# A change to a kernel

A Trainium2 kernel in raw Bass. Each change is traced through the code before it is run; then its result is given, and at the end why.

## The inputs

The reference program's inputs, by name, type and shape:

~~~text
x: float32 [96, 1024]
src: int32 [1632]
dst: int32 [1632]
edge_type_5: int32 [1632]
L0_gnn_edge_type_weights: float32 [4]
L0_gnn_wq: float32 [1024, 1024]
L0_gnn_bq: float32 [1024]
L0_gnn_wk: float32 [1024, 1024]
L0_gnn_bk: float32 [1024]
L0_gnn_wv: float32 [1024, 1024]
L0_gnn_bv: float32 [1024]
L0_gnn_wiq: float32 [1024, 1024]
L0_gnn_biq: float32 [1024]
L0_gnn_wik: float32 [1024, 1024]
L0_gnn_bik: float32 [1024]
L0_gnn_wiv: float32 [1024, 1024]
L0_gnn_biv: float32 [1024]
L0_gnn_wo: float32 [1024, 1024]
L0_gnn_bo: float32 [1024]
L1_gnn_W_self0: float32 [1024, 1024]
L1_gnn_W_neigh0: float32 [1024, 1024]
L1_gnn_b0: float32 [1024]
L1_gnn_W_self1: float32 [1024, 1024]
L1_gnn_W_neigh1: float32 [1024, 1024]
L1_gnn_b1: float32 [1024]
L2_gnn_W: float32 [1024, 1024]
L2_gnn_b: float32 [1024]
L3_gnn_W1: float32 [1024, 256]
L3_gnn_b1: float32 [256]
L3_gnn_W2: float32 [256, 1024]
L3_gnn_b2: float32 [1024]
~~~

## The kernel

This version passes the check below. Parts that the changes do not touch are left out, as marked.

~~~python
import concourse.bass as bass
from concourse import mybir
from contextlib import ExitStack
N, D, F = 96, 1024, 256
P = 128
KC = D // P
H, DH = 16, 64
NE, EC = 1632, 17
# ... lines 9 to 14 stand in the diff
TRI = 32768.0
UNITS, UNIT = 50, 2 * D
RAW, RING = 5, 10
DIRECT_UNITS = (20, 21, 22)
Q, K, V, Q2, K2, V2, O, SAGE0, SAGE1, GCN2, GCN3A, GCN3B = range(12)
# ... lines 20 to 28 stand in the diff
    count, out = [0] * 8, {}
    for t, (name, halves) in enumerate(EVENTS):
        for j in range(halves):
            b = 4 + 2 * (t % 2) + j
            count[b] += 1
            out[name, j] = (b, count[b])
    return out
FILL = bank_fills()
# ... lines 37 to 42 stand in the diff
for _name in ACT_HI:
    for _j in range(1 if _name == "gT" else 2):
        HI_COUNT[_name, _j] = len(HI_COUNT) + 1
def gnn_kernel(nc, x_in, weights, biases, edges, edge_w, out):
    f32, f32r, bf16, i32 = mybir.dt.float32, mybir.dt.float32r, mybir.dt.bfloat16, mybir.dt.int32
    ALU, ACT, AX = mybir.AluOpType, mybir.ActivationFunctionType, mybir.AxisListType
    ctx = ExitStack()
    with ctx:
        def sb(name, shape, dt=f32):
            return ctx.enter_context(nc.sbuf_tensor(name, shape, dt))
        def sem(name):
            return ctx.enter_context(nc.semaphore(name))
        raw = sb("raw", [P, RAW, 2, D])
        w_hi = sb("w_hi", [P, RING, D], f32r)
# ... lines 57 to 59 left out
        ev = sb("ev", [N, 2, D])
        a_hi = sb("a_hi", [P, 3, KC, N], f32r)
        a_lo = sb("a_lo", [P, 3, KC, N], f32r)
        vT = sb("vT", [P, KC, N])
        q2T = sb("q2T", [P, KC, N])
        k2T = sb("k2T", [P, KC, N])
        S = sb("S", [N, EC, N])
        PT = sb("PT", [N, EC, N])
        onehot = PT[:, :, :].rearrange("p c n -> p (c n)").bitcast(bf16).rearrange("p (k c n) -> p k c n", k=2, c=EC)
# ... lines 69 to 85 stand in the diff
        bcol = sb("bcol", [N, 12])
        edges_i = sb("edges_i", [N, 3, EC], i32)
        edges_f = sb("edges_f", [N, 3, EC])
        src, dst, typ = (edges_f[:, n, :] for n in range(3))
# ... lines 90 to 96 stand in the diff
        mterm = sb("mterm", [N, 3, N])
        mask = sb("mask", [N, N])
        ew = sb("ew", [N, 4])
        ews = sb("ews", [N, 4, 4])
        C = sb("C", [N, 2, N])
# ... lines 102 to 111 left out
        nmax = sb("nmax", [N, 2, H])
        rsum = sb("rsum", [N, 2, H])
        psum = [ctx.enter_context(nc.psum_tensor(f"bank{b}", [P, HB], f32)) for b in range(8)]
        x_loaded = [sem(f"x_loaded{j}") for j in range(2)]
        edges_loaded, biases_loaded, ew_loaded = sem("edges_loaded"), sem("biases_loaded"), sem("ew_loaded")
# ... lines 117 to 130 stand in the diff
        max_ready, exp_ready, probs_ready = sem("max_ready"), sem("exp_ready"), sem("probs_ready")
        pool_step, dve_step, act_step = sem("pool_step"), sem("dve_step"), sem("act_step")
        out_ready, stored = sem("out_ready"), sem("stored")
        def tcols(j):
            return slice(j * HC, (j + 1) * HC)
        def hcols(j):
            return slice(j * HB, (j + 1) * HB)
        def tview(b, rows=P, k=HC):
            return psum[b][0:rows, 0:k * N].rearrange("p (c n) -> p c n", n=N)
        block = ctx.enter_context(nc.Block())
        @block.sync
        def _(sp):
            for j in range(2):
                sp.dma_start(x[:, hcols(j)], x_in[:, hcols(j)]).then_inc(x_loaded[j], 16)
            def load(u, r):
                sp.dma_start(raw[:, r, :, :].rearrange("p c n -> p (c n)"), weights[u]).then_inc(raw_loaded[r], 16)
# ... lines 147 to 157 left out
        def _(pool):
            steps = [0]
            def step(ins):
                steps[0] += 1
                ins.then_inc(pool_step, 1)
                pool.wait_ge(pool_step, steps[0])
            g = nc.gpsimd
            step(g.memset(ident[:, :], 0.0))
# ... lines 166 to 182 stand in the diff
            step(g.tensor_copy(key[:, :], key_i[:, :]))
            pool.wait_ge(edges_loaded, 16)
            step(g.tensor_copy(edges_f[:, :, :], edges_i[:, :, :]))
            step(g.tensor_scalar(pair[:, :], src, float(N), 0.0, ALU.mult, ALU.add))
# ... lines 187 to 205 stand in the diff
            w = ews[:, 3, :]
            step(g.tensor_scalar(none, kind[:, :], 0.0, None, ALU.is_equal))
            step(g.tensor_tensor(on, none, ident[:, :], ALU.mult))
            step(g.tensor_tensor(off, none, on, ALU.subtract))
            step(g.tensor_scalar(off, off, NO_EDGE, 0.0, ALU.mult, ALU.add))
            step(g.tensor_scalar(on, on, w[:, 3:4], 0.0, ALU.mult, ALU.add))
            step(g.tensor_tensor(mask[:, :], off, on, ALU.add))
            for k, m in ((1, 3), (2, 0), (3, 1), (4, 2), (5, 3)):
                step(g.tensor_scalar(on, kind[:, :], float(k), w[:, m:m + 1], ALU.is_equal, ALU.mult))
# ... lines 215 to 220 left out
            g.tensor_tensor(A1T[:, :], C[:, 0, :], mdeg[:, 1, :], ALU.mult).then_inc(A1_ready, 1)
            pool.wait_ge(dis_ready, 1)
            for k, (cc, AT) in enumerate(((1, A2T), (0, A3T))):
                by = 1 - k
                step(g.tensor_tensor(atmp[:, 2 * k, :], C[:, cc, :], ident[:, :], ALU.add))
                step(g.tensor_tensor(atmp[:, 2 * k + 1, :], atmp[:, 2 * k, :], dis[:, 1, by * N:(by + 1) * N], ALU.mult))
                g.tensor_scalar(AT[:, :], atmp[:, 2 * k + 1, :], dis[:, 1, 2 * N + by:2 * N + by + 1], 0.0,
                                ALU.mult, ALU.add).then_inc(A23_ready, 1)
# ... lines 229 to 235 stand in the diff
                act.wait_ge(act_step, steps[0])
            def weights_hi(upto):
# ... lines 238 to 244 stand in the diff
                    a.activation(w_hi[:, s % RING, :], raw[:, u % RAW, c, :], ACT.Copy).then_inc(hi_ready, 1)
                    done[0] += 1
            def wait_full(key):
# ... lines 248 to 256 stand in the diff
                    a.activation(a_hi[:, slot, j * HC:j * HC + k, :], tview(b, k=k), ACT.Copy).then_inc(act_hi, 1)
            def transposed_out(name, j, tile):
                b = wait_full((name, j))
                a.activation(tile[:, tcols(j), :], tview(b), ACT.Copy).then_inc(drained[b], 1)
            def norm(layer):
                act.wait_ge(var_ready, layer + 1)
                a.activation(lnc[:, 0:1], mv[:, 1:2], ACT.Sqrt).then_inc(std_ready, 1)
                act.wait_ge(coef_ready, layer + 1)
                for j in range(2):
# ... lines 266 to 339 stand in the diff
            v = nc.vector
            steps, done = [0], [0]
            def step(ins):
                steps[0] += 1
                ins.then_inc(dve_step, 1)
                dve.wait_ge(dve_step, steps[0])
            def weights_lo(upto):
# ... lines 347 to 353 stand in the diff
            def wait_full(key):
                b, n = FILL[key]
                dve.wait_ge(full[b], n)
                return b
            def copy_out(i, j):
                b = wait_full((i, j))
                v.tensor_copy(ev[:, i % 2, hcols(j)], psum[b][0:N, :]).then_inc(drained[b], 1)
            def acts_lo(name, slot, halves=2, k=HC):
                for j in range(halves):
                    b, _ = FILL[name, j]
                    dve.wait_ge(act_hi, HI_COUNT[name, j])
                    v.tensor_tensor(a_lo[:, slot, j * HC:j * HC + k, :], tview(b, k=k),
                                    a_hi[:, slot, j * HC:j * HC + k, :].bitcast(f32), ALU.subtract)\
                        .then_inc(drained[b], 1)
            def transposed_out(name, j, tile):
                b = wait_full((name, j))
                v.tensor_copy(tile[:, tcols(j), :], tview(b)).then_inc(drained[b], 1)
            def residual(i):
                for j in range(2):
                    b = wait_full((i, j))
                    v.tensor_tensor(x[:, hcols(j)], psum[b][0:N, :], x[:, hcols(j)], ALU.add).then_inc(drained[b], 1)
                    dve.wait_ge(drained[b], FILL[i, j][1])
# ... lines 376 to 378 left out
                    else:
                        ins.then_inc(dve_step, 1)
                        steps[0] += 1
            def norm(layer):
                step(v.bn_aggr(mv[:, :], stats[:, :, :].rearrange("p a b -> p (a b)")))
                v.tensor_scalar(mv[:, 1:2], mv[:, 1:2], LN_EPS, None, ALU.add).then_inc(var_ready, 1)
                dve.wait_ge(std_ready, layer + 1)
# ... lines 386 to 467 stand in the diff
                b = wait_full((name, p % 2))
                heads = slice(4 * p, 4 * p + 4)
                v.scalar_tensor_tensor(S[:, heads, :], tview(b, N), SCALE,
                                       mask[:, :].unsqueeze(1).to_broadcast([N, 4, N]), ALU.mult, ALU.add)\
                    .then_inc(drained[b], 1)
                dve.wait_ge(drained[b], FILL[name, p % 2][1])
# ... lines 474 to 518 stand in the diff
            for j in range(2):
                b = wait_full((GCN3B, j))
                v.tensor_tensor(x[:, hcols(j)], psum[b][0:N, :], x[:, hcols(j)], ALU.add).then_inc(out_ready, 1)
        @block.tensor
        def _(pe):
            t = nc.tensor
            owed = [False]
            def refill(key):
                b, n = FILL[key]
                if n > 1:
                    pe.wait_ge(drained[b], n - 1)
                return b
            def wait_drained(key):
                b, n = FILL[key]
                pe.wait_ge(drained[b], n)
            def bias(i):
# ... lines 535 to 550 stand in the diff
                        wait_drained((ready, k // HC))
                    g = 2 * (FIRST_UNIT[i] + first) + k
                    u = g // 2
                    final = last and k == KC - 1
                    if u in DIRECT_UNITS:
                        pe.wait_ge(raw_loaded[u % RAW], 16 * (u // RAW + 1))
                        for j in range(2):
                            ins = t.matmul(psum[FILL[i, j][0]][0:N, :], vT[:, k, :], raw[:, u % RAW, g % 2, hcols(j)],
                                           start=False, stop=False)
                        ins.then_inc(raw_used[u % RAW], 1)
                        continue
                    s = PLACE[g]
                    r = s % RING
                    wait_split(g)
                    hi, lo = a_hi[:, slot, k, :], a_lo[:, slot, k, :]
                    order = ([(j, n) for j in range(2) for n in range(3)] if final else
                             [(0, 0), (1, 0), (0, 1), (1, 1), (0, 2), (1, 2)])
                    for j, n in order:
                        lhs, rhs = ((hi, w_hi), (hi, w_lo), (lo, w_hi))[n]
                        b = FILL[i, j][0]
                        ins = t.matmul(psum[b][0:N, :], lhs, rhs[:, r, hcols(j)], start=False, stop=final and n == 2)
                        if final and n == 2:
                            ins.then_inc(full[b], 1)
                    if final:
                        owed[0] = True
                    else:
                        ins.then_inc(ring_free, 1)
# ... lines 578 to 580 left out
            def transpose(name, tile, j):
# ... lines 582 to 585 left out
                ins.then_inc(full[b], 1)
            def aggregate(name, tile, AT, halves=2, k=HC):
                for j in range(halves):
# ... lines 589 to 593 left out
                    ins.then_inc(full[b], 1)
            def transpose_result(name, i):
                for j in range(2):
                    wait_drained((i, j))
                    transpose(name, ev[:, i % 2, :], j)
            def compare_pairs(name, p):
                c0, c1 = PIECES[p]
                b = refill((name, p % 2))
                o = psum[b][0:N, 0:(c1 - c0) * N]
                t.matmul(o, ones[:, :], diag[:, c0:c1, :].rearrange("p c n -> p (c n)"), start=True, stop=False)
                t.matmul(o.rearrange("p (c n) -> p c n", n=N), ident_b[:, :],
                         tri_b[:, :].unsqueeze(1).to_broadcast([N, c1 - c0, N]), start=False, stop=True)\
                    .then_inc(full[b], 1)
            def pair_keys(name, p):
                c0, c1 = PIECES[p]
                b = refill((name, p % 2))
                for c in range(c0, c1):
# ... lines 611 to 669 stand in the diff
            product(V2, 0, "vT", begin=1, end=2, last=False)
            for e in range(2):
                wait_drained(("q2T", e))
                wait_drained(("k2T", e))
                for j in range(2):
                    b = refill((f"scores{e}", j))
                    for c in range(HC):
                        rows, kk = slice(DH * j, DH * j + DH), HC * e + c
                        ins = t.matmul(psum[b][0:N, c * N:(c + 1) * N], q2T[rows, kk, :], k2T[rows, kk, :],
                                       start=True, stop=True)
                    ins.then_inc(full[b], 1)
            product(V2, 0, "vT", begin=2)
            bias(O)
            for p in range(4):
# ... lines 684 to 688 left out
                ins.then_inc(full[b], 1)
            for e in range(2):
                wait_drained((V2, e))
                for j in range(2):
                    wait_drained((f"probsT{e}", j))
                b = refill(("headsT", e))
                for c in range(HC):
                    for j in range(2):
                        head = 2 * (HC * e + c) + j
                        ins = t.matmul(psum[b][DH * j:DH * j + DH, c * N:(c + 1) * N],
                                       ev[:, V2 % 2, head * DH:(head + 1) * DH], PT[:, 8 * e + 4 * j + c, :],
                                       start=True, stop=True)
# ... lines 701 to 706 stand in the diff
            pe.wait_ge(A1_ready, 1)
            aggregate("mean1T", h, A1T)
            product(SAGE0, 2, "h1T", last=False, end=4)
            pe.wait_ge(A23_ready, 1)
            b = refill(("rowsum", 0))
            t.matmul(psum[b][0:12, 0:N], bcol[:, :], A2T[:, :], start=True, stop=True).then_inc(full[b], 1)
# ... lines 713 to 727 stand in the diff
            b = FILL[GCN3A, 0][0]
            for k in range(KC):
                g = 2 * FIRST_UNIT[GCN3A] + k // 4
                if k % 4 == 0:
                    wait_drained(("h3T", k // HC))
                    wait_split(g)
                r, c = PLACE[g] % RING, slice((k % 4) * F, (k % 4 + 1) * F)
                for n, (lhs, rhs) in enumerate(((a_hi, w_hi), (a_hi, w_lo), (a_lo, w_hi))):
                    ins = t.matmul(psum[b][0:N, 0:F], lhs[:, 1, k, :], rhs[:, r, c], start=False,
                                   stop=(k == KC - 1 and n == 2))
            ins.then_inc(full[b], 1)
            bias(GCN3B)
            wait_drained((GCN3A, 0))
# ... lines 741 to 744 left out
            for j in range(2):
# ... lines 746 to 751 left out
                ins.then_inc(full[b], 1)
# ... lines 753 to 758 left out
def kernel(**inputs):
# ... lines 760 to 763 left out
    for name, transposed in WEIGHTS:
        w = np.asarray(inputs[name])
        w = w.T if transposed else w
        rows, cols = w.shape
# ... lines 768 to 770 left out
    biases = np.zeros((12, D), np.float32)
# ... lines 772 to 786 left out
~~~

## The check

Each version is built for the chip and then run in the instruction-level simulator with its race detector on. The run must end, and the outputs must be finite and agree with the reference within bounds. A version can fail by a data race, a semaphore race, a deadlock, NaN or inf, wrong values, a read of memory that it has not written, or a refusal by the build. The simulator fills memory that was never written with NaN and refuses most reads of bytes that still belong to an earlier tile.

## Change 1, to the kernel above

~~~diff
--- before.py
+++ after.py
@@ -9,6 +9,7 @@
 HB = D // 2
 HC = KC // 2
 TW = HC * N
+SR, BR = 44, 76
 LN_EPS = 1e-5
 SCALE = 1.0 / DH ** 0.5
 NO_EDGE = -1.0e30
@@ -20,9 +21,10 @@
 FIRST_UNIT = {Q: 0, K: 4, V: 8, Q2: 12, K2: 16, V2: 20, O: 24, SAGE0: 28, SAGE1: 36, GCN2: 44, GCN3A: 48, GCN3B: 49}
 SPLIT = [g for g in range(2 * UNITS) if g // 2 not in DIRECT_UNITS]
 PLACE = {g: s for s, g in enumerate(SPLIT)}
+BY_DVE = 1
 BEFORE = {i: sum(g < 2 * u for g in SPLIT) for i, u in FIRST_UNIT.items()}
-EVENTS = [("h0T", 2), ("qT", 2), ("eqA", 2), ("eqB", 2), ("kT", 2), ("keyA", 2), ("keyB", 2), ("vT", 2), ("counts", 1),
-          ("degrees", 1), ("q2T", 2), ("k2T", 2), ("scores0", 2), ("scores1", 2), ("probsT0", 2), ("probsT1", 2),
+EVENTS = [("h0T", 2), ("eqA", 2), ("eqB", 2), ("qT", 2), ("voids", 1), ("kT", 2), ("keyA", 2), ("keyB", 2),
+          ("counts", 1), ("vT", 2), ("degrees", 1), ("q2T", 2), ("k2T", 2), ("scores0", 2), ("scores1", 2), ("probsT0", 2), ("probsT1", 2),
           ("headsT", 2), ("h1T", 2), ("mean1T", 2), ("rowsum", 1), ("hiddenT", 2), ("mean2T", 2), ("h2T", 2),
           ("h3T", 2), ("gT", 1)]
 def bank_fills():
@@ -37,6 +39,7 @@
 for _i in range(12):
     for _j in range(2):
         FILL[_i, _j] = (2 * (_i % 2) + _j, _i // 2 + 1)
+WARM = {"h0T": 18, "h1T": 14, "hiddenT": 2, "h2T": 14, "h3T": 14}
 PIECES = [(0, 5), (5, 9), (9, 13), (13, 17)]
 ACT_HI = ["h0T", "qT", "kT", "vT", "headsT", "h1T", "mean1T", "hiddenT", "mean2T", "h2T", "h3T", "gT"]
 HI_COUNT = {}
@@ -69,17 +72,17 @@
         oh_src, oh_dst = onehot[:, 0], onehot[:, 1]
         diag = S
         oh_key = sb("oh_key", [N, EC, N], bf16)
-        same = sb("same", [N, 5, N], bf16)
-        b_hi = sb("b_hi", [12, D], f32r)
-        b_lo = sb("b_lo", [12, D], f32r)
-        b_raw = ev[0:12, 1, :]
-        sel = sb("sel", [12, 12, N], f32r)
-        sel_f = S[0:12, 0:12, :]
-        rs_hi = sb("rs_hi", [12, N], f32r)
-        rs_lo = sb("rs_lo", [12, N], f32r)
+        same = oh_key
+        b_parts = sb("b_parts", [BR, D], f32r)
+        b_raw = ev[0:BR, 1, :]
+        sel = sb("sel", [SR, 12, N], f32r)
+        sel_f = S[0:SR, 0:12, :]
+        rs = sb("rs", [BR, N], f32r)
+        warm = sb("warm", [P, HB], bf16)
         ident = sb("ident", [N, N])
         ident_b = sb("ident_b", [N, N], bf16)
         ones = sb("ones", [N, N])
+        ones_b = sb("ones_b", [N, 1], bf16)
         tri_b = sb("tri_b", [N, N], bf16)
         iota_i = sb("iota_i", [N, N], i32)
         iota_f = sb("iota_f", [N, N])
@@ -90,7 +93,7 @@
         pair = sb("pair", [N, EC])
         key_i = sb("key_i", [N, EC], i32)
         key = sb("key", [N, EC])
-        dup = sb("dup", [N, EC])
+        live = sb("live", [N, EC])
         kmax = sb("kmax", [N, 4, N])
         kind_i = sb("kind_i", [N, 2, N], i32)
         kind = sb("kind", [N, N])
@@ -117,14 +120,17 @@
         raw_loaded = [sem(f"raw_loaded{r}") for r in range(RAW)]
         raw_used = [sem(f"raw_used{r}") for r in range(RAW)]
         hi_ready = sem("hi_ready")
+        first_hi = sem("first_hi")
         ring_free = sem("ring_free")
         full = [sem(f"full{b}") for b in range(8)]
         drained = [sem(f"drained{b}") for b in range(8)]
         act_hi = sem("act_hi")
         normed = sem("normed")
         var_ready, std_ready, coef_ready = sem("var_ready"), sem("std_ready"), sem("coef_ready")
-        bias_hi, bias_lo, sel_ready, ident_ready = sem("bias_hi"), sem("bias_lo"), sem("sel_ready"), sem("ident_ready")
-        diag_ready, dup_ready, onehots_ready, keys_ready = sem("diag_ready"), sem("dup_ready"), sem("onehots_ready"), sem("keys_ready")
+        cleared, bias_hi, bias_lo = sem("cleared"), sem("bias_hi"), sem("bias_lo")
+        warm_ready, sel_f_ready, sel_ready, ident_ready = sem("warm_ready"), sem("sel_f_ready"), sem("sel_ready"), sem("ident_ready")
+        diag_ready, tri_ready, live_ready = sem("diag_ready"), sem("tri_ready"), sem("live_ready")
+        onehots_ready, keys_ready = sem("onehots_ready"), sem("keys_ready")
         kind_ready, ew_ready, mask_ready = sem("kind_ready"), sem("ew_ready"), sem("mask_ready")
         mdeg_ready, sdeg_ready, dis_ready = sem("mdeg_ready"), sem("sdeg_ready"), sem("dis_ready")
         A1_ready, A23_ready = sem("A1_ready"), sem("A23_ready")
@@ -166,17 +172,18 @@
             g.affine_select(out=ident[:, :], in_=ident[:, :], compare_op=ALU.not_equal, fill=1.0, base=0,
                             pattern=[[-1, N]], channel_multiplier=1).then_inc(ident_ready, 1)
             step(g.memset(sel_f, 0.0))
-            step(g.affine_select(out=sel_f, in_=sel_f, compare_op=ALU.not_equal, fill=1.0, base=0,
-                                 pattern=[[1, 12], [0, N]], channel_multiplier=-1))
-            g.tensor_copy(sel[:, :, :], sel_f).then_inc(sel_ready, 1)
-            pool.wait_ge(ident_ready, 1)
-            step(g.tensor_copy(ident_b[:, :], ident[:, :]))
-            step(g.memset(ones[:, :], 1.0))
-            step(g.affine_select(out=tri_b[:, :], in_=ones[:, :], compare_op=ALU.is_ge, fill=0.0, base=0,
-                                 pattern=[[-1, N]], channel_multiplier=1))
-            step(g.tensor_scalar(tri_b[:, :], tri_b[:, :], TRI, 1.0, ALU.mult, ALU.mult))
-            step(g.memset(bcol[:, :], 0.0))
-            step(g.memset(bcol[:, GCN2:GCN2 + 1], 1.0))
+            for base in (0, 32):
+                ins = g.affine_select(out=sel_f, in_=sel_f, compare_op=ALU.not_equal, fill=1.0, base=base,
+                                      pattern=[[1, 12], [0, N]], channel_multiplier=-1)
+                if base == 0:
+                    step(ins)
+                else:
+                    ins.then_inc(sel_f_ready, 1)
+            pool.wait_ge(bias_hi, 1)
+            pool.wait_ge(sel_f_ready, 1)
+            g.tensor_tensor(b_parts[32:SR, :], b_raw[32:SR, :], b_parts[32:SR, :].bitcast(f32), ALU.subtract)\
+                .then_inc(bias_lo, 1)
+            pool.wait_ge(bias_lo, 1)
             step(g.iota(iota_i[:, :], [[1, N]], base=0, channel_multiplier=0))
             step(g.tensor_copy(iota_f[:, :], iota_i[:, :]))
             step(g.iota(key_i[:, :], [[8, EC]], base=1, channel_multiplier=0))
@@ -187,19 +194,26 @@
             step(g.tensor_tensor(pair[:, :], pair[:, :], dst, ALU.add))
             step(g.tensor_tensor(key[:, :], key[:, :], typ, ALU.add))
             pool.wait_ge(sel_ready, 1)
+            pool.wait_ge(ident_ready, 1)
             g.tensor_tensor(diag[:, :, :], ident[:, :].unsqueeze(1).to_broadcast([N, EC, N]),
                             pair[:, :].unsqueeze(2).to_broadcast([N, EC, N]), ALU.mult).then_inc(diag_ready, 1)
+            step(g.tensor_copy(ident_b[:, :], ident[:, :]))
+            step(g.memset(ones[:, :], 1.0))
+            step(g.tensor_copy(ones_b[:, :], ones[:, 0:1]))
+            step(g.affine_select(out=tri_b[:, :], in_=ones[:, :], compare_op=ALU.is_ge, fill=0.0, base=0,
+                                 pattern=[[1, N]], channel_multiplier=-1))
+            g.tensor_scalar(tri_b[:, :], tri_b[:, :], TRI, 1.0, ALU.mult, ALU.mult).then_inc(tri_ready, 1)
+            step(g.memset(bcol[:, :], 0.0))
+            step(g.memset(bcol[:, GCN2:GCN2 + 1], 1.0))
             for c in range(EC):
                 g.tensor_scalar(oh_src[:, c, :], iota_f[:, :], src[:, c:c + 1], None, ALU.is_equal)\
                     .then_inc(onehots_ready, 1)
                 g.tensor_scalar(oh_dst[:, c, :], iota_f[:, :], dst[:, c:c + 1], None, ALU.is_equal)\
                     .then_inc(onehots_ready, 1)
-            pool.wait_ge(dup_ready, 4)
-            step(g.tensor_scalar(dup[:, :], dup[:, :], -1.0, 1.0, ALU.mult, ALU.add))
-            step(g.tensor_tensor(key[:, :], key[:, :], dup[:, :], ALU.mult))
-            for c in range(EC):
-                g.tensor_scalar(oh_key[:, c, :], iota_f[:, :], dst[:, c:c + 1], key[:, c:c + 1], ALU.is_equal, ALU.mult)\
-                    .then_inc(keys_ready, 1)
+            pool.wait_ge(onehots_ready, 2 * EC)
+            pool.wait_ge(live_ready, 1)
+            g.tensor_tensor(oh_key[:, :, :], oh_dst, live[:, :].unsqueeze(2).to_broadcast([N, EC, N]), ALU.mult)\
+                .then_inc(keys_ready, 1)
             pool.wait_ge(kind_ready, 1)
             pool.wait_ge(ew_ready, 1)
             none, off, on = (mterm[:, n, :] for n in range(3))
@@ -229,7 +243,7 @@
         @block.scalar
         def _(act):
             a = nc.scalar
-            steps, done = [0], [0]
+            steps, done = [0], [BY_DVE]
             def step(ins):
                 steps[0] += 1
                 ins.then_inc(act_step, 1)
@@ -238,7 +252,7 @@
                 while done[0] < min(upto, len(SPLIT)):
                     s = done[0]
                     u, c = divmod(SPLIT[s], 2)
-                    if c == 0 or s == 0:
+                    if c == 0 or s == BY_DVE:
                         act.wait_ge(raw_loaded[u % RAW], 16 * (u // RAW + 1))
                     if s >= RING:
                         act.wait_ge(ring_free, s - RING + 1)
@@ -248,9 +262,11 @@
                 b, n = FILL[key]
                 act.wait_ge(full[b], n)
                 return b
-            def copy_out(i, j, func=ACT.Copy, cols=HB):
-                b = wait_full((i, j))
-                a.activation(ev[:, i % 2, j * HB:j * HB + cols], psum[b][0:N, 0:cols], func).then_inc(drained[b], 1)
+            def copy_out(i, halves=(0, 1), func=ACT.Copy, cols=HB):
+                for j in halves:
+                    b = wait_full((i, j))
+                    a.activation(ev[:, i % 2, j * HB:j * HB + cols], psum[b][0:N, 0:cols], func)\
+                        .then_inc(drained[b], 1)
             def acts_hi(name, slot, halves=2, k=HC):
                 for j in range(halves):
                     b = wait_full((name, j))
@@ -266,74 +282,78 @@
                     a.activation(h[:, hcols(j)], x[:, hcols(j)], ACT.Relu, bias=lnc[:, 2:3], scale=lnc[:, 1:2])\
                         .then_inc(normed, 1)
             act.dma_start(edges_i[:, :, :], edges).then_inc(edges_loaded, 16)
-            act.dma_start(b_raw, biases).then_inc(biases_loaded, 16)
             act.dma_start(ew[:, :], edge_w.to_broadcast([N, 4])).then_inc(ew_loaded, 16)
+            act.wait_ge(cleared, 1)
+            for p in (0, 32, 64):
+                act.dma_start(b_raw[p:p + 12, :], biases).then_inc(biases_loaded, 16)
+            act.wait_ge(biases_loaded, 48)
+            a.activation(b_parts[:, :], b_raw, ACT.Copy).then_inc(bias_hi, 1)
+            act.wait_ge(sel_f_ready, 1)
+            a.activation(sel[:, :, :], sel_f, ACT.Copy).then_inc(sel_ready, 1)
             norm(0)
-            act.wait_ge(biases_loaded, 16)
-            a.activation(b_hi[:, :], b_raw, ACT.Copy).then_inc(bias_hi, 1)
             acts_hi("h0T", 0)
             weights_hi(BEFORE[K] + 2)
-            copy_out(Q, 0)
-            weights_hi(BEFORE[K] + 4)
+            copy_out(Q)
+            weights_hi(BEFORE[V])
             acts_hi("qT", 1)
             weights_hi(BEFORE[V] + 2)
-            copy_out(K, 0)
-            weights_hi(BEFORE[V] + 4)
+            copy_out(K)
+            weights_hi(BEFORE[Q2])
             acts_hi("kT", 2)
-            weights_hi(BEFORE[Q2] + 1)
-            copy_out(V, 0)
-            weights_hi(BEFORE[Q2] + 3)
+            weights_hi(BEFORE[Q2] + 2)
+            copy_out(V)
+            act.wait_ge(ew_loaded, 16)
+            step(a.activation(ews[:, 0, :], ew[:, :], ACT.Abs))
+            step(a.activation(ews[:, 1, :], ews[:, 0, :], ACT.Exp, scale=-1.0))
+            step(a.activation(ews[:, 2, :], ews[:, 1, :], ACT.Ln, bias=1.0))
+            weights_hi(BEFORE[K2])
             b = wait_full(("vT", 0))
             a.activation(vT[:, 0:4, :], tview(b), ACT.Copy).then_inc(drained[b], 1)
             b = wait_full(("vT", 1))
             step(a.activation(vT[:, 4:6, :], tview(b)[:, 0:2, :], ACT.Copy))
             a.activation(a_hi[:, 0, 6:8, :], tview(b)[:, 2:4, :], ACT.Copy).then_inc(act_hi, 2)
-            act.wait_ge(ew_loaded, 16)
-            step(a.activation(ews[:, 0, :], ew[:, :], ACT.Abs))
-            step(a.activation(ews[:, 1, :], ews[:, 0, :], ACT.Exp, scale=-1.0))
-            step(a.activation(ews[:, 2, :], ews[:, 1, :], ACT.Ln, bias=1.0))
-            weights_hi(BEFORE[K2] + 1)
-            copy_out(Q2, 0)
-            weights_hi(BEFORE[K2] + 4)
+            weights_hi(BEFORE[K2] + 2)
+            copy_out(Q2)
+            weights_hi(BEFORE[V2])
             transposed_out("q2T", 0, q2T)
-            weights_hi(BEFORE[V2])
-            copy_out(K2, 0)
+            transposed_out("q2T", 1, q2T)
+            weights_hi(BEFORE[V2] + 1)
+            copy_out(K2)
             transposed_out("k2T", 0, k2T)
-            weights_hi(BEFORE[V2] + 1)
+            weights_hi(BEFORE[V2] + 2)
             for p in range(4):
                 act.wait_ge(max_ready, p + 1)
                 for hh in range(4 * p, 4 * p + 4):
-                    ins = a.activation(S[:, hh, :], S[:, hh, :], ACT.Exp, bias=nmax[:, 1, hh:hh + 1],
-                                       accum_out=rsum[:, 0, hh:hh + 1])
-                    ins.then_inc(exp_ready, 1)
-            weights_hi(BEFORE[O])
-            copy_out(V2, 0)
+                    a.activation(S[:, hh, :], S[:, hh, :], ACT.Exp, bias=nmax[:, 1, hh:hh + 1],
+                                 accum_out=rsum[:, 0, hh:hh + 1]).then_inc(exp_ready, 1)
+                weights_hi(BEFORE[O] + p)
+            copy_out(V2, (0,))
             for p in (0, 2):
                 b = wait_full((f"probsT{p // 2}", p % 2))
                 a.activation(PT[:, 4 * p:4 * p + 4, :], tview(b, N), ACT.Copy).then_inc(drained[b], 1)
             acts_hi("headsT", 1)
-            weights_hi(BEFORE[SAGE0])
+            weights_hi(BEFORE[SAGE0] + 3)
             norm(1)
-            weights_hi(BEFORE[SAGE0] + 1)
+            weights_hi(BEFORE[SAGE0] + 4)
             acts_hi("h1T", 2)
             acts_hi("mean1T", 0)
             b, n = FILL["degrees", 0]
             act.wait_ge(drained[b], n)
             a.activation(dis[:, 0, :], deg[:, :], ACT.Sqrt).then_inc(sdeg_ready, 1)
-            weights_hi(BEFORE[SAGE1])
-            copy_out(SAGE0, 0, ACT.Relu)
-            weights_hi(BEFORE[SAGE1] + 1)
+            weights_hi(BEFORE[SAGE1] + 3)
+            copy_out(SAGE0, (0,), ACT.Relu)
+            weights_hi(BEFORE[SAGE1] + 3)
             acts_hi("hiddenT", 1)
             acts_hi("mean2T", 2)
-            weights_hi(BEFORE[GCN2])
+            weights_hi(BEFORE[GCN2] + 3)
             norm(2)
-            weights_hi(BEFORE[GCN2] + 1)
+            weights_hi(BEFORE[GCN2] + 4)
             acts_hi("h2T", 0)
-            weights_hi(BEFORE[GCN3A])
+            weights_hi(BEFORE[GCN3A] + 3)
             norm(3)
             acts_hi("h3T", 1)
             weights_hi(len(SPLIT))
-            copy_out(GCN3A, 0, ACT.Relu, F)
+            copy_out(GCN3A, (0,), ACT.Relu, F)
             acts_hi("gT", 2, 1, 2)
         @block.vector
         def _(dve):
@@ -347,7 +367,10 @@
                 while done[0] < min(upto, len(SPLIT)):
                     s = done[0]
                     u, c = divmod(SPLIT[s], 2)
-                    dve.wait_ge(hi_ready, s + 1)
+                    if s < BY_DVE:
+                        dve.wait_ge(first_hi, s + 1)
+                    else:
+                        dve.wait_ge(hi_ready, s - BY_DVE + 1)
                     v.tensor_tensor(w_lo[:, s % RING, :], raw[:, u % RAW, c, :], w_hi[:, s % RING, :].bitcast(f32),
                                     ALU.subtract).then_inc(raw_used[u % RAW], 1)
                     done[0] += 1
@@ -386,82 +409,77 @@
                 step(v.reciprocal(lnc[:, 1:2], lnc[:, 0:1]))
                 v.scalar_tensor_tensor(lnc[:, 2:3], mv[:, 0:1], -1.0, lnc[:, 1:2], ALU.mult, ALU.mult)\
                     .then_inc(coef_ready, 1)
+            v.memset(warm[:, :], 0.0).then_inc(warm_ready, 1)
+            v.memset(b_raw, 0.0).then_inc(cleared, 1)
+            v.memset(rs[:, :].bitcast(f32), 0.0).then_inc(cleared, 1)
             for j in range(2):
                 dve.wait_ge(x_loaded[j], 16)
                 step(v.bn_stats(stats[:, j, :], x[:, hcols(j)]))
             norm(0)
-            dve.wait_ge(bias_hi, 1)
-            v.tensor_tensor(b_lo[:, :], b_raw, b_hi[:, :].bitcast(f32), ALU.subtract).then_inc(bias_lo, 1)
+            dve.wait_ge(raw_loaded[0], 16)
+            for s in range(BY_DVE):
+                v.tensor_copy(w_hi[:, s, :], raw[:, 0, s, :]).then_inc(first_hi, 1)
+            weights_lo(BY_DVE)
             acts_lo("h0T", 0)
-            weights_lo(BEFORE[K] + 2)
-            dve.wait_ge(bias_lo, 1)
-            copy_out(Q, 1)
             weights_lo(BEFORE[K] + 4)
-            acts_lo("qT", 1)
-            def mark_voids(p):
+            def mark_same(name, p):
                 c0, c1 = PIECES[p]
-                b = wait_full((("eqA", "eqB")[p // 2], p % 2))
-                v.tensor_tensor(same[:, 0:c1 - c0, :], tview(b, N, c1 - c0),
+                b = wait_full((name, p % 2))
+                v.tensor_tensor(same[:, c0:c1, :], tview(b, N, c1 - c0),
                                 pair[:, c0:c1].unsqueeze(2).to_broadcast([N, c1 - c0, N]), ALU.is_equal)\
                     .then_inc(drained[b], 1)
-                dve.wait_ge(drained[b], FILL[(("eqA", "eqB")[p // 2], p % 2)][1])
-                v.reduce_max(dup[:, c0:c1], same[:, 0:c1 - c0, :], AX.X).then_inc(dup_ready, 1)
-                dve.wait_ge(dup_ready, p + 1)
-            weights_lo(BEFORE[K] + 5)
             dve.wait_ge(diag_ready, 1)
-            mark_voids(0)
-            mark_voids(1)
-            weights_lo(BEFORE[K] + 7)
-            mark_voids(2)
-            mark_voids(3)
-            weights_lo(BEFORE[V] + 2)
-            copy_out(K, 1)
-            weights_lo(BEFORE[V] + 4)
+            mark_same("eqA", 0)
+            mark_same("eqA", 1)
+            weights_lo(BEFORE[K] + 6)
+            mark_same("eqB", 2)
+            mark_same("eqB", 3)
+            weights_lo(BEFORE[V])
+            acts_lo("qT", 1)
+            weights_lo(BEFORE[V] + 3)
+            b = wait_full(("voids", 0))
+            v.tensor_scalar(live[:, :], psum[b][0:N, 0:EC], 0.0, None, ALU.is_equal).then_inc(drained[b], 1)
+            dve.wait_ge(drained[b], FILL["voids", 0][1])
+            v.tensor_tensor(live[:, :], live[:, :], key[:, :], ALU.mult).then_inc(live_ready, 1)
+            weights_lo(BEFORE[Q2])
             acts_lo("kT", 2)
-            def last_keys(p):
+            def last_keys(name, p):
                 c0, c1 = PIECES[p]
-                b = wait_full((("keyA", "keyB")[p // 2], p % 2))
+                b = wait_full((name, p % 2))
                 v.tensor_reduce(out=kmax[:, p, :], in_=tview(b, N, c1 - c0).rearrange("p c d -> p d c"), axis=AX.X,
                                 op=ALU.max).then_inc(drained[b], 1)
-            weights_lo(BEFORE[V] + 6)
-            last_keys(0)
-            last_keys(1)
-            weights_lo(BEFORE[V] + 7)
-            last_keys(2)
-            last_keys(3)
+            weights_lo(BEFORE[Q2] + 4)
+            last_keys("keyA", 0)
+            last_keys("keyA", 1)
+            weights_lo(BEFORE[Q2] + 5)
+            last_keys("keyB", 2)
+            last_keys("keyB", 3)
             for p in range(4):
                 b, n = FILL[("keyA", "keyB")[p // 2], p % 2]
                 dve.wait_ge(drained[b], n)
-            weights_lo(BEFORE[Q2] + 1)
-            copy_out(V, 1)
             step(v.tensor_tensor(kmax[:, 0:2, :], kmax[:, 0:2, :], kmax[:, 2:4, :], ALU.max))
             step(v.tensor_tensor(kmax[:, 0, :], kmax[:, 0, :], kmax[:, 1, :], ALU.max))
             step(v.tensor_copy(kind_i[:, 0, :], kmax[:, 0, :]))
             step(v.tensor_scalar(kind_i[:, 1, :], kind_i[:, 0, :], 7, None, ALU.bitwise_and))
             v.tensor_copy(kind[:, :], kind_i[:, 1, :]).then_inc(kind_ready, 1)
-            weights_lo(BEFORE[Q2] + 3)
+            dve.wait_ge(act_step, 3)
+            v.scalar_tensor_tensor(ews[:, 3, :], ew[:, :], 0.0, ews[:, 2, :], ALU.max, ALU.add).then_inc(ew_ready, 1)
+            weights_lo(BEFORE[Q2] + 7)
+            b = wait_full(("counts", 0))
+            v.tensor_copy(C[:, :, :], tview(b, N, 2)).then_inc(drained[b], 1)
+            weights_lo(BEFORE[K2])
             b, _ = FILL["vT", 1]
             dve.wait_ge(act_hi, HI_COUNT["vT", 1])
             v.tensor_tensor(a_lo[:, 0, 6:8, :], tview(b)[:, 2:4, :], a_hi[:, 0, 6:8, :].bitcast(f32), ALU.subtract)\
                 .then_inc(drained[b], 1)
-            dve.wait_ge(act_step, 4)
-            v.scalar_tensor_tensor(ews[:, 3, :], ew[:, :], 0.0, ews[:, 2, :], ALU.max, ALU.add).then_inc(ew_ready, 1)
-            weights_lo(BEFORE[Q2] + 6)
-            b = wait_full(("counts", 0))
-            v.tensor_copy(C[:, :, :], tview(b, N, 2)).then_inc(drained[b], 1)
-            weights_lo(BEFORE[K2] + 1)
-            copy_out(Q2, 1)
-            weights_lo(BEFORE[K2] + 2)
+            weights_lo(BEFORE[K2] + 4)
             b = wait_full(("degrees", 0))
             step(v.tensor_scalar(mdeg[:, 0, :], psum[b][0:N, 0:N], 1.0, None, ALU.max))
             v.reciprocal(mdeg[:, 1, :], mdeg[:, 0, :]).then_inc(mdeg_ready, 1)
             v.tensor_scalar(deg[:, :], psum[b][0:N, 0:2 * N + 2], 1.0, None, ALU.add).then_inc(drained[b], 1)
-            weights_lo(BEFORE[K2] + 4)
-            transposed_out("q2T", 1, q2T)
-            weights_lo(BEFORE[V2])
-            copy_out(K2, 1)
+            weights_lo(BEFORE[V2] + 1)
             transposed_out("k2T", 1, k2T)
-            weights_lo(BEFORE[V2] + 1)
+            weights_lo(BEFORE[V2] + 2)
             dve.wait_ge(mask_ready, 1)
             for p in range(4):
                 name = f"scores{p // 2}"
@@ -474,45 +492,48 @@
                 step(v.reduce_max(nmax[:, 0, heads], S[:, heads, :], AX.X))
                 v.tensor_scalar(nmax[:, 1, heads], nmax[:, 0, heads], -1.0, None, ALU.mult).then_inc(max_ready, 1)
             for p in range(4):
+                weights_lo(BEFORE[O] + p)
                 heads = slice(4 * p, 4 * p + 4)
                 dve.wait_ge(exp_ready, 4 * p + 4)
                 step(v.reciprocal(rsum[:, 1, heads], rsum[:, 0, heads]))
                 v.tensor_tensor(S[:, heads, :], S[:, heads, :],
                                 rsum[:, 1, heads].unsqueeze(2).to_broadcast([N, 4, N]), ALU.mult)\
                     .then_inc(probs_ready, 1)
-            weights_lo(BEFORE[O])
+            weights_lo(BEFORE[O] + 3)
             copy_out(V2, 1)
             for p in (1, 3):
                 b = wait_full((f"probsT{p // 2}", p % 2))
                 v.tensor_copy(PT[:, 4 * p:4 * p + 4, :], tview(b, N)).then_inc(drained[b], 1)
             acts_lo("headsT", 1)
-            weights_lo(BEFORE[SAGE0])
+            weights_lo(BEFORE[SAGE0] + 2)
             residual(O)
             norm(1)
-            weights_lo(BEFORE[SAGE0] + 1)
+            weights_lo(BEFORE[SAGE0] + 4)
             acts_lo("h1T", 2)
             acts_lo("mean1T", 0)
             dve.wait_ge(sdeg_ready, 1)
             v.reciprocal(dis[:, 1, :], dis[:, 0, :]).then_inc(dis_ready, 1)
-            weights_lo(BEFORE[SAGE0] + 6)
+            weights_lo(BEFORE[SAGE0] + 8)
             b = wait_full(("rowsum", 0))
-            step(v.tensor_copy(rs_hi[:, :], psum[b][0:12, 0:N]))
-            v.tensor_tensor(rs_lo[:, :], psum[b][0:12, 0:N], rs_hi[:, :].bitcast(f32), ALU.subtract)\
+            for p in (0, 32):
+                step(v.tensor_copy(rs[p:p + 12, :], psum[b][0:12, 0:N]))
+            v.tensor_tensor(rs[64:76, :], psum[b][0:12, 0:N], rs[0:12, :].bitcast(f32), ALU.subtract)\
                 .then_inc(drained[b], 1)
-            weights_lo(BEFORE[SAGE1])
+            weights_lo(BEFORE[SAGE1] + 2)
             b = wait_full((SAGE0, 1))
             v.tensor_scalar(ev[:, SAGE0 % 2, hcols(1)], psum[b][0:N, :], 0.0, None, ALU.max).then_inc(drained[b], 1)
-            weights_lo(BEFORE[SAGE1] + 1)
+            weights_lo(BEFORE[SAGE1] + 3)
             acts_lo("hiddenT", 1)
             acts_lo("mean2T", 2)
-            weights_lo(BEFORE[GCN2])
+            weights_lo(BEFORE[GCN2] + 2)
             residual(SAGE1)
             norm(2)
-            weights_lo(BEFORE[GCN2] + 1)
+            weights_lo(BEFORE[GCN2] + 4)
             acts_lo("h2T", 0)
-            weights_lo(BEFORE[GCN3A])
+            weights_lo(BEFORE[GCN3A] + 2)
             residual(GCN2)
             norm(3)
+            weights_lo(BEFORE[GCN3A] + 3)
             acts_lo("h3T", 1)
             weights_lo(len(SPLIT))
             acts_lo("gT", 2, 1, 2)
@@ -535,16 +556,21 @@
                 halves, cols = (1, F) if i == GCN3A else (2, HB)
                 for j in range(halves):
                     b = refill((i, j))
-                    terms = [(sel[:, i, :], b_hi), (sel[:, i, :], b_lo)]
                     if i == GCN2:
                         if j == 0:
                             wait_drained(("rowsum", 0))
-                        terms = [(rs_hi[:, :], b_hi), (rs_hi[:, :], b_lo), (rs_lo[:, :], b_hi)]
-                    for n, (lhs, rhs) in enumerate(terms):
-                        ins = t.matmul(psum[b][0:N, 0:cols], lhs, rhs[:, j * HB:j * HB + cols], start=(n == 0), stop=False)
-                        if owed[0]:
-                            ins.then_inc(ring_free, 1)
-                            owed[0] = False
+                        lhs, rows = rs[:, :], BR
+                    else:
+                        lhs, rows = sel[:, i, :], SR
+                    ins = t.matmul(psum[b][0:N, 0:cols], lhs, b_parts[0:rows, j * HB:j * HB + cols], start=True,
+                                   stop=False)
+                    if owed[0]:
+                        ins.then_inc(ring_free, 1)
+                        owed[0] = False
+            def keep_warm(name, count):
+                b = refill((name, 0))
+                for _ in range(count):
+                    t.matmul(psum[b][0:N, :], warm[:, 0:N], warm[:, :], start=True, stop=True)
             def product(i, slot, ready, first=0, last=True, begin=0, end=KC):
                 for k in range(begin, end):
                     if k % HC == 0:
@@ -611,59 +637,69 @@
                     ins = t.matmul(psum[b][0:N, (c - c0) * N:(c - c0 + 1) * N], oh_src[:, c, :], oh_key[:, c, :],
                                    start=True, stop=True)
                 ins.then_inc(full[b], 1)
+            pe.wait_ge(warm_ready, 1)
+            keep_warm("h0T", WARM["h0T"])
+            pe.wait_ge(sel_ready, 1)
+            pe.wait_ge(bias_lo, 1)
+            bias(Q)
             pe.wait_ge(ident_ready, 1)
             for j in range(2):
                 pe.wait_ge(normed, j + 1)
                 transpose("h0T", h, j)
-            pe.wait_ge(sel_ready, 1)
-            pe.wait_ge(bias_lo, 1)
-            bias(Q)
             product(Q, 0, "h0T")
             bias(K)
             product(K, 0, "h0T", end=2, last=False)
-            transpose_result("qT", Q)
-            product(K, 0, "h0T", begin=2, end=4, last=False)
             pe.wait_ge(diag_ready, 1)
+            pe.wait_ge(tri_ready, 1)
             for p in (0, 1):
                 compare_pairs("eqA", p)
-            product(K, 0, "h0T", begin=4, end=6, last=False)
+            product(K, 0, "h0T", begin=2, end=4, last=False)
             for p in (2, 3):
                 compare_pairs("eqB", p)
+            product(K, 0, "h0T", begin=4, end=6, last=False)
+            transpose_result("qT", Q)
             product(K, 0, "h0T", begin=6)
             bias(V)
-            product(V, 0, "h0T", end=2, last=False)
+            product(V, 0, "h0T", end=1, last=False)
+            for p, name in enumerate(("eqA", "eqA", "eqB", "eqB")):
+                wait_drained((name, p % 2))
+            b = refill(("voids", 0))
+            for c in range(EC):
+                ins = t.matmul(psum[b][0:N, c:c + 1], same[:, c, :], ones_b[:, :], start=True, stop=True)
+            ins.then_inc(full[b], 1)
+            product(V, 0, "h0T", begin=1, end=6, last=False)
             transpose_result("kT", K)
-            product(V, 0, "h0T", begin=2, end=4, last=False)
-            pe.wait_ge(onehots_ready, 2 * EC)
-            pe.wait_ge(keys_ready, EC)
-            for p in (0, 1):
-                pair_keys("keyA", p)
-            product(V, 0, "h0T", begin=4, end=6, last=False)
-            for p in (2, 3):
-                pair_keys("keyB", p)
             product(V, 0, "h0T", begin=6)
             bias(Q2)
             product(Q2, 1, "qT", end=2, last=False)
-            transpose_result("vT", V)
-            product(Q2, 1, "qT", begin=2, end=4, last=False)
+            pe.wait_ge(onehots_ready, 2 * EC)
+            pe.wait_ge(keys_ready, 1)
+            for p in (0, 1):
+                pair_keys("keyA", p)
+            product(Q2, 1, "qT", begin=2, end=3, last=False)
+            for p in (2, 3):
+                pair_keys("keyB", p)
+            product(Q2, 1, "qT", begin=3, end=4, last=False)
             b = refill(("counts", 0))
             for n, (lhs, rhs) in enumerate(((oh_src, oh_dst), (oh_dst, oh_src))):
                 for c in range(EC):
                     ins = t.matmul(psum[b][0:N, n * N:(n + 1) * N], lhs[:, c, :], rhs[:, c, :], start=(c == 0),
                                    stop=(c == EC - 1))
             ins.then_inc(full[b], 1)
-            product(Q2, 1, "qT", begin=4)
+            product(Q2, 1, "qT", begin=4, end=6, last=False)
+            transpose_result("vT", V)
+            product(Q2, 1, "qT", begin=6)
             bias(K2)
-            product(K2, 2, "kT", end=1, last=False)
+            product(K2, 2, "kT", end=2, last=False)
             wait_drained(("counts", 0))
             b = refill(("degrees", 0))
             for n in range(2):
                 t.matmul(psum[b][0:N, n * N:(n + 1) * N], ones[:, :], C[:, n, :], start=True, stop=True)
                 ins = t.matmul(psum[b][0:N, 2 * N + n:2 * N + n + 1], C[:, n, :], ones[:, 0:1], start=True, stop=True)
             ins.then_inc(full[b], 1)
-            product(K2, 2, "kT", begin=1, end=2, last=False)
+            product(K2, 2, "kT", begin=2, end=6, last=False)
             transpose_result("q2T", Q2)
-            product(K2, 2, "kT", begin=2)
+            product(K2, 2, "kT", begin=6)
             bias(V2)
             product(V2, 0, "vT", end=1, last=False)
             transpose_result("k2T", K2)
@@ -701,6 +737,7 @@
                 ins.then_inc(full[b], 1)
             product(O, 1, "headsT")
             bias(SAGE0)
+            keep_warm("h1T", WARM["h1T"])
             for j in range(2):
                 pe.wait_ge(normed, 2 + j + 1)
                 transpose("h1T", h, j)
@@ -713,15 +750,18 @@
             product(SAGE0, 2, "h1T", last=False, begin=4)
             product(SAGE0, 0, "mean1T", first=4)
             bias(SAGE1)
+            keep_warm("hiddenT", WARM["hiddenT"])
             transpose_result("hiddenT", SAGE0)
             aggregate("mean2T", ev[:, SAGE0 % 2, :], A1T)
             product(SAGE1, 1, "hiddenT", last=False)
             product(SAGE1, 2, "mean2T", first=4)
             bias(GCN2)
+            keep_warm("h2T", WARM["h2T"])
             pe.wait_ge(normed, 6)
             aggregate("h2T", h, A2T)
             product(GCN2, 0, "h2T")
             bias(GCN3A)
+            keep_warm("h3T", WARM["h3T"])
             pe.wait_ge(A23_ready, 2)
             pe.wait_ge(normed, 8)
             aggregate("h3T", h, A3T)
~~~

### Trace

1. Hunks in order.
- Constants: `SR, BR = 44, 76`, `BY_DVE = 1`, `WARM`. `EVENTS` is reordered and gains "voids", so banks 4 to 7 are renumbered.
- Buffers: `same` becomes `oh_key`. `b_parts`, a 44-row `sel` and a 76-row `rs` replace the hi/lo pairs. `warm`, `ones_b` and `live` are new.
- Semaphores: `first_hi`, `cleared`, `warm_ready`, `sel_f_ready`, `tri_ready`, `live_ready`.
- Pool: two-base select, bias subtraction, flipped triangle, one `oh_key` product.
- ACT: three bias DMAs, `sel` copy, both halves of Q, K, V, Q2, K2, new weight prefetch points.
- DVE: memsets, first `w_hi`, `mark_same`, `live`, `rs` in three row groups.
- PE: one bias matmul, `keep_warm`, "voids", reordered products and transposes.

2. Do stacked bias rows give the old sum? ACT copies 76 rows of `b_raw`: rows 0-11, 32-43 and 64-75 come from DMA, the rest from `v.memset(b_raw, 0.0)`. Pool turns rows 32-43 into the low part. The select fills where i-p+base is 0, so p=i and p=32+i; rows 12-31 stay 0. `sel` over 44 rows gives hi+lo. `rs` holds hi, hi, lo at 0, 32, 64 against hi, lo, hi, which are the old three terms. The gaps 12-31 and 44-63 of `rs` were zeroed. No unwritten row enters either contraction.

3. Who orders `b_raw`? DVE memset, `cleared` 1, ACT DMAs, `wait_ge(biases_loaded, 48)` for all three, ACT copy, `bias_hi`, Pool, `bias_lo`, PE. ACT later writes `ev[:, 1]` for K after `full`, and PE passed `bias_lo` before `bias(Q)`. Could the second `cleared` increment meet `wait_ge(cleared, 1)` first? Both memsets are on VectorE, whose queue the Trainium skill's PSUM page calls strict FIFO, so the first increment is the `b_raw` one.

4. `rs` memset, then `step(v.tensor_copy(rs[p:p+12]...))`: many DVE `step` waits (bn_stats and later) lie between, on increments of later DVE instructions. PE reads `rs` after `drained` of rowsum. The memset is through `.bitcast(f32)`; whether a builder objects to an f32 zero in an f32r operand is not something the Trainium skill says. Zero has the same bits, so the value is unharmed.

5. Legality. Pool touches SBUF only, rows 32-43. `rs[64:76]` takes PSUM rows 0-11 and SBUF rows 0-11: one PSUM input, one SBUF tensor input. Warm matmuls are bf16 with 512 fp32 outputs, one bank. `rs`, `sel`, `b_parts` start at partition 0. SBUF use shrinks, since b_hi plus b_lo (8192 bytes) become 4096 and `same` goes.

6. Duplicate logic. The new triangle keeps TRI where m-p>=0, so `same[p,c,m]` is 1 only for m<p with equal pairs. Voids sums over p for column m: the number of later duplicates p>m. `live` is (count==0)*key, the old rule (m>p on row p) seen from the other side. Keys reach 129 plus a type under 8, exact in bf16.

7. `same` shares bytes with `oh_key`. DVE writes, `drained` of all four pieces, PE reads, `full`, DVE `live`, `live_ready`, Pool writes. Pool also waits `onehots_ready` 34. The alias is ordered. `S`: ACT finishes reading `sel_f` before `sel_ready`, on which Pool waits before `diag`.

8. Bank fills. Bank 4: h0T 1, eqB 2, voids 3, keyA 4, counts 5, degrees 6, k2T 7, scores1 8, probsT1 9, h1T 10, then rowsum, mean2T, h3T. Bank 5: h0T 1, eqB 2, keyA 3, k2T 4. Bank 6: eqA 1, qT 2, kT 3, keyB 4, vT 5, q2T 6, scores0 7. PE issues in this order: eqA, eqB, qT, voids, kT, keyA, keyB, counts, vT, degrees, q2T. Each `refill` waits n-1, and each event half has one `drained` increment, q2T now both by ACT.

9. Does `keep_warm` overwrite live data? h1T waits `drained[4]` 9 (probsT1). hiddenT and h2T are on bank 6, after mean1T and hiddenT; h3T is on bank 4, after mean2T. `drained` of mean1T, hiddenT and mean2T comes from the DVE low part, itself behind `act_hi`; that of probsT1 comes from ACT's copy into `PT`. The real transposes overwrite on the same engine in order. Nothing reads the warm output.

10. Weight ring, start. DVE writes slot 0 after `raw_loaded[0]`, `first_hi`, then lo with `raw_used`. ACT starts at s=1 and waits raw because `s == BY_DVE`. DVE waits `hi_ready` s for s>=1, matching ACT's count. ACT s=10 waits `ring_free` 1. `wait_split` is left out; the only increment marking lo is `raw_used`, whose count is unchanged.

11. Deadlock, with BEFORE: K 8, V 16, Q2 24, K2 32, V2 40, O 42, SAGE0 50, SAGE1 66, GCN2 82, GCN3A 90. Early: DVE lo to 12 needs hi 11, which follows `copy_out(Q)`; Q needs lo 0-7 only. eqA needs K through s=9; eqB s=11; qT s=13, with DVE lo at 14 before eqB and 16 before acts_lo. Voids needs s=16, and lo reached 19. kT needs s=21, lo 24.

12. Middle: keyA needs s=25 and Pool; DVE lo 28 needs hi 27, after `copy_out(V)`, which needs lo 23. Counts needs s=27 with keys drained. vT needs s=29; lo 31 precedes it. Degrees needs s=33; lo 36 precedes it. q2T needs s=37; DVE's `weights_lo(41)` supplies 36 and 37 before needing hi 40, which ACT gives after q2T. K2's last lo, 39, also comes before that stall point.

13. Attention: ACT hi 42-44 needs `ring_free` up to 35, already past. u25 needs the direct unit 20 released, done before scores. DVE at p=3 needs hi 44, issued after ACT's p=3 exps.

14. Late: hi 52 needs ring 43, that is O's s=42, whose lo exists. hi 68 needs s=58; DVE lo 57 precedes the rowsum wait, and PE reaches rowsum at s=53. hi 84 needs s=74 and hi 92 needs s=82, both after their activations. The owed release rides on the first bias matmul, once. No cycle appears.

15. `act_step`: the three `ews` steps now come before the vT step, and DVE waits 3 instead of 4. The count agrees. `HI_COUNT` order is unchanged on ACT. `ev` reuse stays behind the transposes through `full`.

16. Forecast: no fault was met. The riskiest accesses are `same` over `oh_key`, closed by `pool.wait_ge(live_ready, 1)`, and the f32 memset of `rs`, which keeps some doubt about the build. A pass is expected.

Verdict before the run: it passes the check (chance of passing: 80 in 100).

### Result

The version passed the check.

## Why change 1 passed

A near version failed with a data race:

~~~text
RaceCondition: Serialization hazard (Pool instruction with Q7 core 2 reading SBUF partitions 32-47 then Pool instruction with Q7 core 0 reading SBUF partitions 32-47): the earlier instruction is Pool instruction #10 and engine Pool is only synchronized with Pool instructions through #9 when the current instruction issues; two Q7 cores both reading, or both writing, the same 16 SBUF partitions at the same time can corrupt data and hang the Pool engine (seen on trn2 hardware). Make the Pool engine wait for the earlier instruction's completion before it issues the current one.
Earlier instruction:
[cut]
~~~

From that version to this one:

~~~diff
--- before.py
+++ after.py
@@ -121,4 +121,5 @@
         raw_used = [sem(f"raw_used{r}") for r in range(RAW)]
         hi_ready = sem("hi_ready")
+        first_hi = sem("first_hi")
         ring_free = sem("ring_free")
         full = [sem(f"full{b}") for b in range(8)]
@@ -180,6 +181,8 @@
                     ins.then_inc(sel_f_ready, 1)
             pool.wait_ge(bias_hi, 1)
+            pool.wait_ge(sel_f_ready, 1)
             g.tensor_tensor(b_parts[32:SR, :], b_raw[32:SR, :], b_parts[32:SR, :].bitcast(f32), ALU.subtract)\
                 .then_inc(bias_lo, 1)
+            pool.wait_ge(bias_lo, 1)
             step(g.iota(iota_i[:, :], [[1, N]], base=0, channel_multiplier=0))
             step(g.tensor_copy(iota_f[:, :], iota_i[:, :]))
@@ -365,5 +368,8 @@
                     s = done[0]
                     u, c = divmod(SPLIT[s], 2)
-                    dve.wait_ge(hi_ready, s + 1)
+                    if s < BY_DVE:
+                        dve.wait_ge(first_hi, s + 1)
+                    else:
+                        dve.wait_ge(hi_ready, s - BY_DVE + 1)
                     v.tensor_tensor(w_lo[:, s % RING, :], raw[:, u % RAW, c, :], w_hi[:, s % RING, :].bitcast(f32),
                                     ALU.subtract).then_inc(raw_used[u % RAW], 1)
@@ -413,5 +419,5 @@
             dve.wait_ge(raw_loaded[0], 16)
             for s in range(BY_DVE):
-                v.tensor_copy(w_hi[:, s, :], raw[:, 0, s, :]).then_inc(hi_ready, 1)
+                v.tensor_copy(w_hi[:, s, :], raw[:, 0, s, :]).then_inc(first_hi, 1)
             weights_lo(BY_DVE)
             acts_lo("h0T", 0)
@@ -433,8 +439,7 @@
             weights_lo(BEFORE[V] + 3)
             b = wait_full(("voids", 0))
-            step(v.tensor_scalar(live[:, :], psum[b][0:N, 0:EC], 0.0, None, ALU.is_equal))
+            v.tensor_scalar(live[:, :], psum[b][0:N, 0:EC], 0.0, None, ALU.is_equal).then_inc(drained[b], 1)
+            dve.wait_ge(drained[b], FILL["voids", 0][1])
             v.tensor_tensor(live[:, :], live[:, :], key[:, :], ALU.mult).then_inc(live_ready, 1)
-            dve.wait_ge(live_ready, 1)
-            v.engine_nop().then_inc(drained[b], 1)
             weights_lo(BEFORE[Q2])
             acts_lo("kT", 2)
~~~

The fragile place is the Pool subtraction. `g.tensor_tensor(b_parts[32:SR, :], ...)` starts at partition 32, so by the message Q7 core 0 serves partitions 32-47. The select before it reads `sel_f` from partition 0 over 44 rows, so core 2 reads its rows 32-43. `pool.wait_ge(bias_hi, 1)` does not order the two, because ACT's copy into `b_parts` waits on `cleared` and `biases_loaded`, never on the select.

The near version lacked `pool.wait_ge(sel_f_ready, 1)`. Its message names core 2 reading partitions 32-47, then core 0 reading them. Its earlier instruction is cut, but the printed code leaves one candidate: the base-32 `affine_select` is the last Pool instruction before the subtraction, and the only one after the last `step` wait.

The rule comes from the message: two cores both reading, or both writing, the same 16 partitions need a completion wait between the instructions. The Trainium skill's GPSIMD page adds that consecutive Pool instructions are no barrier between cores.

The added `pool.wait_ge(bias_lo, 1)` guards the other side. The subtraction writes with core 0, and the next `iota` over 96 rows writes partitions 32-47 with core 2. A version lacking only that wait was not run.

On a chip. No chip run of this version is shown, and a pass in the simulator leaves that open.

The trace in hindsight. Recounting BEFORE, the fills of banks 4, 5 and 6, and the ring positions gives the trace's numbers. Steps 8 and 10 to 14 carried the forecast by closing bank reuse, `hi_ready` counts and deadlock. Step 3 followed `bias_hi` for the data but never asked which Q7 core serves partition 32, and step 5 checked the same instruction only for memory and rows, so neither wait beside the subtraction was weighed. The pass settles step 4's doubt whether the build takes the f32 memset of `rs`. Steps 10 and 11 rest partly on the left-out `wait_split`.

To carry over. When a Pool instruction is added whose operand starts above partition 0, count its Q7 cores from that start and check for a completion wait against its Pool neighbours on both sides, reads against reads and writes against writes, even where they share no data.
